# A change to a kernel

A Trainium2 kernel in raw Bass for eight cores. Each change is traced through the code before it is run; then its result is given, and at the end why.

## The inputs

From the reference program:

~~~python
kernel_name = 'mk_recurrent_d1_jaxref_1024_19e06c'
def setup_inputs(seed: int = 0):
    np.random.seed(seed)
    _w = jnp.asarray
    def _L0_attn_setup():
        import jax, jax.numpy as jnp
        import numpy as np
        EMBED_DIM = 1024
        NUM_HEADS = 16
        CONTEXT = 250
        MAX_PERIOD = 10000.0
        HEAD_DIM = EMBED_DIM // NUM_HEADS
        def _apply_rope(q, k):
            B, H, T, D = q.shape
            ds = jnp.arange(D // 2, dtype=jnp.float32)
            freqs = jnp.exp(ds * (-np.log(MAX_PERIOD) * 2.0 / D))
            ts = jnp.arange(T, dtype=jnp.float32)
            ang = ts[:, None] * freqs[None, :]
            cos = jnp.cos(ang)
            sin = jnp.sin(ang)
            def rot(x):
                xr = x.reshape(B, H, T, D // 2, 2)
                xa, xb = (xr[..., 0], xr[..., 1])
                ya = xa * cos - xb * sin
                yb = xa * sin + xb * cos
                return jnp.stack([ya, yb], axis=-1).reshape(B, H, T, D)
            return (rot(q), rot(k))
        key = jax.random.key(seed)
        k1, k2, k3 = jax.random.split(key, 3)
        B, T = (2, 2048)
        query = jax.random.normal(k1, (B, T, EMBED_DIM), jnp.float32)
        in_proj_w = jax.random.normal(k2, (3 * EMBED_DIM, EMBED_DIM), jnp.float32) * EMBED_DIM ** (-0.5)
        out_proj_w = jax.random.normal(k3, (EMBED_DIM, EMBED_DIM), jnp.float32) * EMBED_DIM ** (-0.5)
        return {'query': query, 'in_proj_w': in_proj_w, 'out_proj_w': out_proj_w}
    _L0_attn_in = _L0_attn_setup()
    def _L0_ffn_setup():
        import jax, jax.numpy as jnp
        import numpy as np
        import math
        D_IN = 1024
        FEATURES = (4096, 4096, 1024)
        BATCH, SEQ = (8, 2048)
        def _conn_dense(kernel_bool, x):
            w = jnp.where(kernel_bool, jnp.float32(1.0), jnp.float32(-1.0))
            return x @ w
        key = jax.random.key(seed)
        kx, kk0, kk1, kk2 = jax.random.split(key, 4)
        x = jax.random.normal(kx, (BATCH, SEQ, D_IN), dtype=jnp.float32)
        k0 = jax.random.randint(kk0, (2 * D_IN, FEATURES[0]), 0, 2).astype(jnp.bool_)
        k1 = jax.random.randint(kk1, (FEATURES[0], FEATURES[1]), 0, 2).astype(jnp.bool_)
        k2 = jax.random.randint(kk2, (FEATURES[1], FEATURES[2]), 0, 2).astype(jnp.bool_)
        s0 = jnp.asarray(1.0 / math.sqrt(2 * D_IN), dtype=jnp.float32)
        s1 = jnp.asarray(1.0 / math.sqrt(FEATURES[0]), dtype=jnp.float32)
        s2 = jnp.asarray(1.0 / math.sqrt(FEATURES[1]), dtype=jnp.float32)
        return {'x': x, 'k0': k0, 'k1': k1, 'k2': k2, 's0': s0, 's1': s1, 's2': s2}
    _L0_ffn_in = _L0_ffn_setup()
    _d = {
        "L0_attn_query": _L0_attn_in["query"],
        "L0_attn_in_proj_w": _L0_attn_in["in_proj_w"],
        "L0_attn_out_proj_w": _L0_attn_in["out_proj_w"],
        "L0_ffn_k0": _L0_ffn_in["k0"],
        "L0_ffn_k1": _L0_ffn_in["k1"],
        "L0_ffn_k2": _L0_ffn_in["k2"],
        "L0_ffn_s0": _L0_ffn_in["s0"],
        "L0_ffn_s1": _L0_ffn_in["s1"],
        "L0_ffn_s2": _L0_ffn_in["s2"],
    }
    _x0 = _d["L0_attn_query"]
    _d["L0_attn_query"] = jax.random.normal(jax.random.fold_in(jax.random.key(seed), 1), (8, 2048, 1024), dtype=_x0.dtype)
    del _x0
    return _d
~~~

## The kernel

This version passes the check below. Parts that the changes do not touch are left out, as marked.

~~~python
import numpy as np
import ml_dtypes
import concourse.bass as bass
import concourse.mybir as mybir
from concourse.bass_utils import run_bass_kernel_spmd
F32 = mybir.dt.float32
F16 = mybir.dt.float16
BF16 = mybir.dt.bfloat16
F8 = mybir.dt.float8e4
U8 = mybir.dt.uint8
U16 = mybir.dt.uint16
U32 = mybir.dt.uint32
AF = mybir.ActivationFunctionType
ALU = mybir.AluOpType
T_SEQ = 2048
DM = 1024
NB = 4
# ... lines 18 to 24 stand in the diff
LEFT = {1: "a11", 2: "a12", 3: "s4", 4: "a22", 5: "a21", 6: "s2", 7: "s3"}
BANK = {1: 0, 2: 0, 6: 1, 7: 1, 4: 1, 5: 2, 3: 2}
RAW = {1: 0, 2: 2, 3: 3}
TSUM = {5: 0, 6: 1, 7: 2, 4: 3}
# ... lines 29 to 41 left out
def build_nc():
# ... lines 43 to 57 left out
    dw2 = nc.dram_tensor("w2s", [4, 2, 128, 4096], U8, kind="Internal")
    dwb = nc.dram_tensor("wps", [16, 128, 2048], BF16, kind="Internal")
    def sbuf(name, shape, dtype):
        return nc.alloc_sbuf_tensor(name, shape, dtype)
    def at(name, shape, dtype, base, off):
        return nc.alloc_sbuf_tensor_at(name, shape, dtype, offset=nc.lookup_mloc(base).addr + off)
# ... lines 64 to 70 stand in the diff
    vv = [sbuf(f"v{i}", [128, 1024], BF16) for i in range(6)]
    att = sbuf("att", [128, 24 * 1024], U8)
    xb = sbuf("xb", [128, 1024], F32)
    xr = sbuf("xr", [128, 1024], F16)
# ... lines 75 to 80 stand in the diff
    mng = sbuf("mng", [128, 8], F32)
    sums = sbuf("sums", [128, 8], F32)
    rec = sbuf("rec", [128, 8], F32)
    eps, fin, sg, sab = small[:, 0:1], small[:, 1:2], small[:, 2:5], small[:, 5:8]
    sc = small[:, 8:11]
    ident = at("ident", [128, 128], F16, s2[0], 0)
# ... lines 87 to 89 left out
    first = [at(f"first{i}", [128, 4096], U8, h2, i * 8192 + 4096) for i in range(4)]
    Tb = [at(f"T{i}", [128, 768], F32, att, i * 3072) for i in range(2)]
# ... lines 92 to 99 left out
    ps = [nc.alloc_psum_tensor(f"ps{i}", [128, 512], F32) for i in range(8)]
    def sem(name):
        return nc.alloc_semaphore(name)
# ... lines 103 to 119 left out
    s_w2b = sem("dma_w2_T4_store")
    s_Q = [sem(f"dma_Q{i}") for i in range(4)]
    s_ob = [sem(f"dma_ob{i}") for i in range(4)]
    s_out = [sem(f"dma_out{i}") for i in range(4)]
# ... lines 124 to 129 stand in the diff
    p_v = sem("pe_v")
    p_sc = sem("pe_scores")
    p_av = sem("pe_av")
    p_xT = sem("pe_xT")
    p_op = sem("pe_outproj")
    a_f0 = sem("act_f0")
    a_s1 = sem("act_s1")
    a_c11 = sem("act_c11")
    a_r22 = sem("act_c22")
    a_r21 = sem("act_c21")
    a_r12 = sem("act_c12")
# ... lines 141 to 143 left out
    a_av = sem("act_av")
# ... lines 145 to 147 left out
    a_t2 = sem("act_T2")
    a_t4 = sem("act_T4")
    a_t2w = sem("act_w2_T2")
    a_t4w = sem("act_w2_T4")
    d_s2 = sem("dve_s2")
    d_s3 = sem("dve_s3")
    d_c22 = sem("dve_c22")
    d_c21 = sem("dve_c21")
    d_c12 = sem("dve_c12")
    v_h1 = sem("dve_h1_sums")
# ... lines 158 to 163 left out
    v_conv = sem("dve_conv")
# ... lines 165 to 167 left out
    v_t1 = sem("dve_T1")
    v_t3 = sem("dve_T3")
    v_y = sem("dve_block0_B21")
    v_c11 = sem("dve_block0_B11")
    v_c22 = sem("dve_block0_B22")
# ... lines 173 to 186 left out
        swmask += [2 * i + 1, 2 * i]
    def wg(b, g):
        return 10 * b + g
    def wg2(b, c):
# ... lines 191 to 196 stand in the diff
    ring_loads = [0] * 8
    def ring_add(key, slot):
        ring_loads[slot] += 1
        ring[key] = (slot, ring_loads[slot])
# ... lines 201 to 206 left out
    K2_SLOT = {(0, 0): 0, (0, 1): 1, (1, 0): 2, (2, 0): 3, (1, 1): 4, (2, 1): 5, (3, 0): 6, (3, 1): 7}
    for (qi, i), slot in K2_SLOT.items():
        ring_add(("k2", qi, i), slot)
    ring_seq = []
# ... lines 211 to 219 stand in the diff
    for n, key in enumerate(ring_seq):
        ring_add(key, n % 8)
    def ring_wait(e, key):
        slot, count = ring[key]
        e.wait_ge(s_F[slot], 16 * count)
    def ring_tile(key):
# ... lines 226 to 235 stand in the diff
                    conv_no[("f2", b, m, i)] = len(conv_no) + 1
    def wp_tile(kind, j):
        return j % 2 if kind == "qk" else 2 + j % 2
# ... lines 239 to 269 left out
    def x3_tile(g):
        return first[0] if g == 0 else ringP[g % 2]
    def x2_tile(g):
        return first[1] if g == 0 else ringP[2]
    def y_tile(g):
        return first[2] if g == 0 else ringP[3]
    def quad(h, name):
        return h[:, QUAD[name] * 4096:(QUAD[name] + 1) * 4096]
# ... lines 278 to 284 left out
    def ring_key_free(key):
# ... lines 286 to 300 left out
        if kind == "k2":
# ... lines 302 to 304 left out
            if qi == 1:
                return [(p_w, f2_done(0, 1, 7)), (s_w2a, 16 * 2)]
            if qi == 2:
                return [(p_w, f2_done(0, 1, 4)), (s_w2b, 16 * 2)]
            return [(p_w, f2_done(0, 1, 3))]
# ... lines 310 to 316 stand in the diff
        def _(e):
            held = {}
            def load(key, src):
                slot, _n = ring[key]
                for s, val in held.get(slot, []):
                    e.wait_ge(s, val)
                e.dma_start(ringF[slot][:], src).then_inc(s_F[slot], 16)
                held[slot] = ring_key_free(key)
            def load_seq(n):
                key = ring_seq[n]
                if key[0] == "d":
                    if key[1] == 1:
                        e.wait_ge(s_dst[key[2] % 4], 16 * 2)
                    load(key, dw0.ap()[key[2]])
                elif key[0] == "f1":
                    _k, b, g, m = key
                    if m in RAW:
                        load(key, dk1.ap()[g, RAW[m]])
                    else:
                        load(key, dw1.ap()[g, TSUM[m]])
                else:
                    _k, b, m, i = key
                    if m in RAW:
                        load(key, dk2.ap()[RAW[m], i])
                    else:
                        load(key, dw2.ap()[TSUM[m], i])
            def load_r(g, qi):
                load(("r", g, qi), dk1.ap()[g, qi])
            def prob_transpose(b, s):
                c, h = divmod(s, 2)
                e.wait_ge(v_p, 32 * b + 2 * s + 2)
                if 8 * b + c >= 2:
# ... lines 349 to 354 stand in the diff
                dst = xn[:].rearrange("p (c n) -> p c n", c=8)[:, :, j * 128:(j + 1) * 128]
                e.dma_start_transpose(dst, xr[:]).then_inc(s_xT, 16)
            def load_q(b, kind, j):
# ... lines 358 to 379 left out
            def load_tables(b):
                if b:
                    e.wait_ge(a_av, 8 * b)
                cols = slice(b * 512, (b + 1) * 512)
                e.dma_start(cosb[:], dcos.ap()[:, cols]).then_inc(s_tab, 16)
                e.dma_start(sinb[:], dsin.ap()[:, cols]).then_inc(s_tab, 16)
# ... lines 386 to 403 left out
            for b in range(NB):
                base = 78 * (b - 1)
                if b:
                    load_seq(base + 8)
                    load_seq(base + 9)
                    for r in range(8):
                        if r in (1, 2, 3, 5, 6, 7):
                            load_seq(base + 8 + [0, 2, 3, 4, 0, 5, 6, 7][r])
                        if b >= 2 and r < 6 or 4 <= r < 6:
                            load_q(b, "qk", r + 2)
                        if r == 5:
                            load_q(b, "v", 2)
# ... lines 416 to 426 stand in the diff
                        elif pos == 5 and g + 2 < 8:
                            load_r(g + 2, 1)
                        elif pos == 6 and g + 2 < 8:
                            load_r(g + 2, 2)
                        elif pos == 0 and 1 <= g < 7:
# ... lines 432 to 462 left out
            for n in range(8):
                tt, fh = out_tile(NB - 1, n)
                e.wait_ge(v_out, 8 * (NB - 1) + n + 1)
                rows = slice((NB - 1) * 512 + tt * 128, (NB - 1) * 512 + (tt + 1) * 128)
                e.dma_start(dout.ap()[rows, fh * 512:fh * 512 + 512], ob[n % 4][:]).then_inc(s_fin[n % 4], 16)
            for i in range(4):
                e.wait_ge(s_out[i], 16 * 2 * (NB - 1))
                e.wait_ge(s_fin[i], 16 * 2)
        @block.gpsimd
        def _(e):
# ... lines 473 to 629 left out
        def _(e):
            bank_free = {}
            def wait_bank(bk):
                if bk in bank_free:
                    e.wait_ge(*bank_free[bk])
            def ln_transposes(t):
# ... lines 636 to 639 left out
                src = xr0 if t % 2 else xr
                for c in range(8):
                    ins = e.transpose(ps[bk][:].bitcast(F16)[:, c * 128:(c + 1) * 128],
# ... lines 643 to 645 left out
            def f0_unit(b, g, u):
# ... lines 647 to 652 left out
                else:
                    key = ("d", b, g)
                    ring_wait(e, key)
                w = ring_tile(key)[:].bitcast(F8)
                for kc in range(8):
                    col = (u * 8 + kc) * 128
                    ins = e.matmul(ps[bk][:], w[:, col:col + 128], xn[:, kc * 512:kc * 512 + 512],
                                   start=kc == 0, stop=kc == 7)
                ins.then_inc(p_f0, 1)
# ... lines 662 to 671 left out
            def qk_unit(b, g, isk):
# ... lines 673 to 676 left out
                for kc in range(8):
                    col = (isk * 8 + kc) * 128
                    ins = e.matmul(ps[bk][:], w[:, col:col + 128], xn[:, kc * 512:kc * 512 + 512],
                                   start=kc == 0, stop=kc == 7)
                ins.then_inc(p_qk, 1)
                bank_free[bk] = (v_rope, 16 * b + 2 * g + isk + 1)
            def v_unit(b, g):
# ... lines 684 to 688 left out
                for kc in range(8):
                    w = ringP[wp_tile("v", 2 * half + kc // 4)][:].bitcast(BF16)
                    ins = e.matmul(ps[bk][:], xn[:, kc * 512 + tt * 128:kc * 512 + tt * 128 + 128],
                                   w[:, kc % 4 * 512:kc % 4 * 512 + 512], start=kc == 0, stop=kc == 7)
                ins.then_inc(p_v, 1)
                bank_free[bk] = (a_v, 8 * b + g + 1)
            def scores(b, s):
                c = s // 2
                e.wait_ge(v_rope, 16 * b + 2 * c + 2)
                for j in range(2):
                    i = 2 * (s % 2) + j
# ... lines 700 to 706 stand in the diff
                                       qT[o:o + 64, c * 512 + i * 128:c * 512 + i * 128 + 128],
                                       kT[o:o + 64, c * 768 + i * 128 + f:c * 768 + i * 128 + 384],
                                       start=True, stop=True)
                        ins.then_inc(p_sc, 1)
                        bank_free[bk] = (v_ttr, 2 * n + hh + 1)
            def attend(b, c):
                if c == 0:
# ... lines 714 to 720 stand in the diff
                        kt = 4 * b + i - 2 + o // 128
# ... lines 722 to 748 stand in the diff
                if g == 0:
                    if m == 1:
                        e.wait_ge(a_f0, 32 * b + 30)
                    if m == 6:
                        e.wait_ge(v_h1, 8 * b + 8)
                if m == 2:
                    e.wait_ge(a_s1, w_no + 1)
                elif m == 7:
                    e.wait_ge(d_s2, w_no + 1)
                elif m == 4:
                    e.wait_ge(d_s3, w_no + 1)
                elif m == 3:
                    e.wait_ge(d_c22, w_no + 1)
                w = w[:].bitcast(F8)
                a = quad(h1, LEFT[m])
                fresh = m in (1, 6, 5)
                for fc in range(2):
                    for kc in range(16):
                        col = (fc * 16 + kc) * 128
                        ins = e.matmul(ps[bk][:, fc * 256:fc * 256 + 256], w[:, col:col + 128],
                                       a[:, kc * 256:kc * 256 + 256],
                                       start=fresh and fc == 0 and kc == 0, stop=fc == 1 and kc == 15,
                                       skip_group_check=True)
                ins.then_inc(p_w, 1)
                if m == 2:
                    bank_free[0] = (a_c11, w_no + 1)
                elif m == 4:
                    bank_free[1] = (d_c21, w_no + 1)
                elif m == 3:
                    bank_free[2] = (d_c12, w_no + 1)
            def product2(b, c, m):
                w_no = wg2(b, c)
# ... lines 781 to 794 stand in the diff
                elif m == 7:
                    e.wait_ge(d_s2, w_no + 1)
                elif m == 4:
                    e.wait_ge(d_s3, w_no + 1)
                elif m == 3:
                    e.wait_ge(d_c22, w_no + 1)
                a = quad(h2, LEFT[m]) if m in (1, 2, 4, 5) else quad(h1, {6: "a12", 7: "a11", 3: "a22"}[m])
                fresh = m in (1, 6, 5)
                for kc in range(16):
# ... lines 804 to 815 left out
                    else:
                        key = ("f2", b, m, i)
                        if kc % 8 == 0 and c == 0:
                            if m in RAW:
                                e.wait_ge(v_conv, conv_no[key])
                            else:
                                ring_wait(e, key)
                        w = ring_tile(key)[:].bitcast(F8)
                    ins = e.matmul(ps[bk][:], a[:, kc * 256 + c * 128:kc * 256 + c * 128 + 128],
                                   w[:, kc % 8 * 512:kc % 8 * 512 + 512], start=fresh and kc == 0, stop=kc == 15,
                                   skip_group_check=True)
                ins.then_inc(p_w, 1)
# ... lines 828 to 833 left out
            def outproj(b, n):
                tt, fh = out_tile(b, n)
                bk = 6 + n % 2
                if n == 0:
                    e.wait_ge(a_av, 8 * b + 8)
# ... lines 839 to 841 left out
                for c in range(8):
                    w = ringP[WO_TILE[2 * fh + c // 4]][:].bitcast(BF16)
                    ins = e.matmul(ps[bk][:], qT[:, c * 512 + tt * 128:c * 512 + tt * 128 + 128],
                                   w[:, c % 4 * 512:c % 4 * 512 + 512], start=c == 0, stop=c == 7)
                ins.then_inc(p_op, 1)
# ... lines 847 to 851 left out
            for b in range(NB):
# ... lines 853 to 863 left out
                for t in range(56):
                    g, pos = divmod(t, 7)
                    if t % 3 == 0 and t // 3 < 16:
# ... lines 867 to 873 stand in the diff
                    product2(b, k % 2, F2_ORDERS[b][k // 2])
        @block.scalar
        def _(e):
            def ln_inv(t):
# ... lines 878 to 881 left out
                e.activation(lnst[:, o + 15:o + 16], lnst[:, o + 14:o + 15], AF.Exp, scale=-0.5).then_inc(a_inv, 1)
            def ln_evict(t):
                e.wait_ge(p_xT, t + 1)
                dst = xn[:].rearrange("p (c n) -> p c n", c=8)[:, :, t * 128:(t + 1) * 128]
                src = ps[7 - t % 2][:].bitcast(F16).rearrange("p (c n) -> p c n", c=8)
                e.copy(dst, src).then_inc(a_xT, 1)
            def cast(b, n):
# ... lines 889 to 900 left out
                e.copy(ringP[t][:].bitcast(BF16), stage[n % 4][:]).then_inc(a_cast, 1)
            def f0_evict(b, g, u):
# ... lines 903 to 905 left out
                dst = h1[:, 0:16384].rearrange("p (kh th kc n) -> p kh th kc n", kh=2, th=2, kc=16)[:, kh, :, 2 * g + fc]
                e.activation(dst, ps[k % 3][:].rearrange("p (th n) -> p th n", th=2), AF.Relu,
                             scale=sg[:, 0:1]).then_inc(a_f0, 1)
            def exps(b, s, j):
# ... lines 910 to 914 left out
                for hh in range(2):
                    e.wait_ge(v_ttr, 2 * n + hh + 1)
                    dst = Pb[s % 2][:, (2 * j + hh) * 384 + f:(2 * j + hh) * 384 + 384]
                    src = Tb[n % 2][:, hh * 384 + f:hh * 384 + 384]
                    col = 2 * (n % 4) + hh
                    e.activation(dst, src, AF.Exp, bias=mng[:, col:col + 1], scale=-1.0,
# ... lines 921 to 929 stand in the diff
                if m == 1:
                    e.wait_ge(p_w, f1_done(b, g, 1))
                    if w_no >= 2:
                        e.wait_ge(a_r21, w_no - 1)
                    e.copy(s1[par][:], ps[0][:]).then_inc(a_s1, 1)
                elif m == 2:
                    e.wait_ge(p_w, f1_done(b, g, 2))
                    e.activation(h2_part("a11", g), ps[0][:], AF.Relu, scale=sg[:, 1:2]).then_inc(a_c11, 1)
                elif m == 5:
                    e.wait_ge(d_c22, w_no + 1)
                    e.activation(h2_part("a22", g), s3[par][:], AF.Relu, scale=sg[:, 1:2]).then_inc(a_r22, 1)
                elif m == 4:
                    e.wait_ge(d_c21, w_no + 1)
                    e.activation(h2_part("a21", g), s1[par][:], AF.Relu, scale=sg[:, 1:2]).then_inc(a_r21, 1)
                elif m == 3:
                    e.wait_ge(d_c12, w_no + 1)
                    e.activation(h2_part("a12", g), s2[par][:], AF.Relu, scale=sg[:, 1:2]).then_inc(a_r12, 1)
            def t_cast(g, which, half):
                cols = slice(half * 2048, half * 2048 + 2048)
                if which == 2:
                    t, s, bias, scale = x2_tile(g), a_t2, 3.0, -2.0
                else:
                    t, s, bias, scale = ring_tile(("r", g, 2)), a_t4, -4.0, 2.0
# ... lines 953 to 955 left out
            def silu(b, m, c, src):
# ... lines 957 to 961 left out
                e.activation(gb[n % 2][:], src, AF.Silu, scale=fin[:]).then_inc(s, 1)
            def w2_cast(which, i):
                if which == 2:
                    w, s, bias, scale = quad(h1, "s4")[:, i * 2048:(i + 1) * 2048].bitcast(U8), a_t2w, 3.0, -2.0
                else:
                    w, s, bias, scale = ring_tile(("k2", 2, i))[:], a_t4w, -4.0, 2.0
                e.wait_ge(v_x4w, i + 1)
                e.activation(w.bitcast(F8), w, AF.Copy, bias=bias, scale=scale, saturate=False).then_inc(s, 1)
# ... lines 970 to 976 left out
            for b in range(NB):
                done = 0
                for kind, r, j in phase_a():
                    if kind == "f":
                        f0_evict(b, j // 4, j % 4)
                    if kind == "v":
                        e.wait_ge(p_v, 8 * b + j + 1)
                        half, tt = divmod(j, 4)
                        e.copy(vv[(4 * b + tt) % 6][:, half * 512:half * 512 + 512],
                               ps[5 + j % 2][:]).then_inc(a_v, 1)
                    if done < min(WP_CASTS[r], 12 if b == 0 else KEPT0 if b == 1 else 0) and (r >= 0 or j >= 4):
                        cast(b, done)
                        done += 1
                if b == 0:
# ... lines 991 to 997 stand in the diff
                    if s < 16 and r < 2:
                        exps(b, s, r)
                    if t % 6 == 3 and t >= 9:
# ... lines 1001 to 1004 left out
                    if b == 0 and g < 8:
                        if pos < 2:
                            t_cast(g, 4, pos)
                        elif g + 1 < 8:
                            if pos in (4, 5):
                                t_cast(g + 1, 2, pos - 4)
                for k in range(14):
                    m, c = F2_ORDERS[b][k // 2], k % 2
                    w_no = wg2(b, c)
# ... lines 1014 to 1019 stand in the diff
                        silu(b, 2, c, ps[3 * c][:])
                    elif m == 7:
                        e.wait_ge(d_c22, w_no + 1)
                        silu(b, 7, c, s3[c][:])
                    elif m == 4:
                        e.wait_ge(d_c21, w_no + 1)
                        silu(b, 4, c, s1[c][:])
                    elif m == 3:
                        e.wait_ge(d_c12, w_no + 1)
# ... lines 1029 to 1032 left out
        def _(e):
            own = 0
            def mark(ins):
                nonlocal own
                ins.then_inc(v_own, 1)
# ... lines 1038 to 1049 left out
            def ln_norm(t, buf):
                o = 16 * (t % 2)
                e.wait_ge(a_inv, t + 1)
                dst = xr
                if t < 4:
                    if t >= 2:
                        e.wait_ge(p_xT, t - 1)
                    if t % 2:
                        dst = xr0
# ... lines 1059 to 1064 left out
            def diff(dst, plus2, minus, done):
                mark(e.tensor_tensor(dst.bitcast(U16), plus2.bitcast(U16), minus.bitcast(U16), op=ALU.subtract))
                settle()
                e.tensor_scalar(dst.bitcast(U32), dst.bitcast(U32), 6, None,
                                op0=ALU.logical_shift_left).then_inc(done, 1)
# ... lines 1070 to 1082 left out
            def conv(key):
                if key not in conv_no:
                    return
                ring_wait(e, key)
                w = ring_tile(key)[:].bitcast(U32)
                signs(w, w, v_conv)
            def wsum(g, q):
# ... lines 1090 to 1121 left out
                elif q == 3:
                    ring_wait(e, ("r", g, 2))
# ... lines 1124 to 1127 left out
                    if g >= 2:
                        e.wait_ge(p_w, f1_done(0, g - 1, 2))
                    signs(y.bitcast(U32), r[2].bitcast(U32), v_y)
                    e.wait_ge(v_y, g + 1)
# ... lines 1132 to 1135 left out
                elif q == 5:
# ... lines 1137 to 1139 left out
                    else:
                        e.wait_ge(v_t1, g + 1)
# ... lines 1142 to 1144 left out
            def rope(b, g, isk):
                n = 16 * b + 2 * g + isk
                dst = kT[:, g * 768 + 256:g * 768 + 768] if isk else qT[:, g * 512:(g + 1) * 512]
                bank = ps[3 + isk]
# ... lines 1149 to 1157 left out
                e.tensor_add(dst, tr[:], sw[:]).then_inc(v_rope, 1)
            def h1_sums(b, g):
                cols = slice(g * 512, (g + 1) * 512)
                a11, a21, a12, a22, t2, t3, t4 = [quad(h1, n)[:, cols]
                                                  for n in ("a11", "a21", "a12", "a22", "s2", "s3", "s4")]
                e.wait_ge(a_f0, 32 * b + 4 * g + 4)
                if b == 1 and g == 0:
                    e.wait_ge(s_w2, 16 * 4)
                mark(e.tensor_sub(t3, a11, a21))
                settle()
                mark(e.tensor_add(a21, a21, a22))
                settle()
                mark(e.tensor_sub(t2, a21, a11))
# ... lines 1171 to 1190 stand in the diff
                    settle()
                    e.tensor_add(a21[:, cols], a21[:, cols], a22[:, cols]).then_inc(v_h2, 1)
# ... lines 1193 to 1201 stand in the diff
                if m == 6:
                    e.wait_ge(a_s1, w_no + 1)
                    if w_no >= 2:
                        e.wait_ge(a_r12, w_no - 1)
                    e.tensor_add(s2[par][:], s1[par][:], ps[bk + 1][:]).then_inc(d_s2, 1)
                elif m == 7:
                    if w_no >= 2:
                        e.wait_ge(a_r22, w_no - 1)
                    e.tensor_add(s3[par][:], s1[par][:], ps[bk + 1][:]).then_inc(d_s3, 1)
                elif m == 5:
                    e.wait_ge(d_s3, w_no + 1)
                    e.tensor_sub(s3[par][:], s3[par][:], ps[bk + 2][:]).then_inc(d_c22, 1)
                elif m == 4:
                    e.tensor_add(s1[par][:], s1[par][:], ps[bk + 1][:]).then_inc(d_c21, 1)
                elif m == 3:
                    e.tensor_sub(s2[par][:], s2[par][:], ps[bk + 2][:]).then_inc(d_c12, 1)
            def rowmax(b, s, j):
                i = 2 * (s % 2) + j
                n = 32 * b + 2 * s + j
                f = first_col(b, i)
                if n >= 2:
                    e.wait_ge(a_exp, 2 * n - 2)
# ... lines 1224 to 1230 stand in the diff
                i = 2 * (s % 2) + j
                n = 32 * b + 2 * s + j
                f = first_col(b, i)
                e.wait_ge(a_exp, 2 * n + 2)
                cc = slice(2 * (n % 4), 2 * (n % 4) + 2)
                mark(e.reciprocal(rec[:, cc], sums[:, cc]))
                settle()
                for hh in range(2):
                    pr = Pb[s % 2][:, (2 * j + hh) * 384 + f:(2 * j + hh) * 384 + 384]
                    col = 2 * (n % 4) + hh
                    ins = e.tensor_scalar_mul(pr, pr, rec[:, col:col + 1])
                ins.then_inc(v_p, 1)
            def finish(b, n):
# ... lines 1244 to 1247 left out
                e.tensor_mul(gb[n % 2][:], gb[n % 2][:], ps[6 + n % 2][:]).then_inc(v_mul, 1)
# ... lines 1249 to 1251 left out
            def w2_raw(qi, i, area, m):
                e.wait_ge(p_w, f1_done(0, 7, m))
                ring_wait(e, ("k2", qi, i))
# ... lines 1255 to 1257 left out
            def w2_t1(i):
                r11, r12 = ring_tile(("k2", 0, i))[:], ring_tile(("k2", 1, i))[:]
                ring_wait(e, ("k2", 1, i))
# ... lines 1261 to 1264 left out
                e.wait_ge(p_w, f1_done(0, 7, 7))
                e.tensor_scalar(quad(h1, "s3")[:, i * 2048:(i + 1) * 2048].bitcast(U32), r11.bitcast(U32), 6, None,
                                op0=ALU.logical_shift_left).then_inc(v_t1w, 1)
            def w2_x(i):
                r11, r12, r21, r22 = [ring_tile(("k2", qi, i))[:] for qi in range(4)]
                x2 = quad(h1, "s4")[:, i * 2048:(i + 1) * 2048]
                ring_wait(e, ("k2", 3, i))
                e.wait_ge(p_w, f1_done(0, 7, 3))
# ... lines 1273 to 1300 left out
            e.tensor_scalar_mul(sg[:, 1:2], sg[:, 1:2], H2_SCALE).then_inc(v_scal, 1)
            conv0(0)
            for b in range(NB):
# ... lines 1304 to 1307 left out
                for r in range(8):
# ... lines 1309 to 1313 left out
                    rope(b, r, 1)
                    if b == 0 and r >= 5:
                        for q in {5: (1,), 6: (2,), 7: (5, 3)}[r]:
# ... lines 1317 to 1322 stand in the diff
                else:
                    for i in range(4):
# ... lines 1325 to 1331 stand in the diff
                    s, r = divmod(t, 3)
                    if s < 16:
                        if r < 2:
                            rowmax(b, s, r)
                        if r > 0:
                            scale_p(b, s, r - 1)
                    if b == 0:
                        if t < 2:
# ... lines 1340 to 1347 stand in the diff
                    for j in range(4):
                        n = 4 * (b + 1) + j
                        if b + 1 < NB and t == LN_SLOT[j]:
                            ln_stat(n, xb, s_x, 16 * (n - 3))
                        if b + 1 < NB and t == LN_SLOT[j] + 2:
# ... lines 1353 to 1359 left out
                    if b == 0 and t == 52:
                        w2_raw(0, 0, "s2", 6)
                        w2_raw(0, 1, "s2", 6).then_inc(v_b2, 1)
                    if b == 0 and t == 54:
                        w2_raw(2, 0, "a21", 5).then_inc(v_b2, 1)
# ... lines 1365 to 1371 stand in the diff
                    w2_x(0)
                    w2_x(1)
# ... lines 1374 to 1389 stand in the diff
                        combine(b, w_no, m, 3 * c, f2_done(b, c, m))
                    if m in OUTPUT_OF:
                        finish(b, 2 * OUTPUTS[b].index(OUTPUT_OF[m]) + c)
                    if b and k % 2 == 0 and k >= 4 and k + 4 < 14 and F2_ORDERS[b][k // 2 + 2] in RAW:
# ... lines 1394 to 1441 left out
~~~

## The check

Each version is built for the chip and then run in the instruction-level simulator with its race detector on. The run must end, and the outputs must be finite and agree with the reference within bounds. A version can fail by a data race, a semaphore race, a deadlock, NaN or inf, wrong values, a read of memory that it has not written, or a refusal by the build. The simulator fills memory that was never written with NaN and refuses most reads of bytes that still belong to an earlier tile.

## Change 1, to the kernel above

~~~diff
--- before.py
+++ after.py
@@ -18,7 +18,10 @@
 NEG_BIG = -1.0e30
 H2_SCALE = 2.0 ** -10
 F1_ORDER = [1, 6, 2, 7, 5, 4, 3]
-F2_ORDERS = [[1, 2, 5, 6, 7, 4, 3]] * (NB - 1) + [[1, 5, 6, 7, 4, 3, 2]]
+FT_ORDER = [1, 2, 6, 7, 4, 5, 3]
+FT_OUT = {2: "c11", 4: "c21", 5: "c22", 3: "c12"}
+QUAD_OF = {"c11": "a11", "c21": "a21", "c22": "a22", "c12": "a12"}
+F2_ORDERS = [[1, 2, 5, 6, 7, 4, 3]] + [[1, 5, 2, 6, 7, 4, 3]] * (NB - 2) + [[1, 5, 6, 7, 4, 3, 2]]
 OUTPUTS = [["c11", "c22", "c21", "c12"]] * (NB - 1) + [["c22", "c21", "c12", "c11"]]
 OUTPUT_OF = {2: "c11", 7: "c22", 4: "c21", 3: "c12"}
 QUAD = dict(a11=0, a21=1, a12=2, a22=3, s2=4, s3=5, s4=6)
@@ -64,7 +67,8 @@
     xn = sbuf("xn", [128, 8 * 512], F16)
     h1 = sbuf("h1", [128, 7 * 4096], F16)
     h2 = sbuf("h2", [128, 4 * 4096], F16)
-    ringF = [sbuf(f"ringF{i}", [128, 4096], U8) for i in range(8)]
+    ringA = sbuf("ringA", [128, 8 * 4096], U8)
+    ringF = [ringA[:, i * 4096:(i + 1) * 4096] for i in range(8)]
     ringP = [sbuf(f"ringP{i}", [128, 4096], U8) for i in range(4)]
     qT = sbuf("qT", [128, 8 * 512], BF16)
     kT = sbuf("kT", [128, 8 * 768], BF16)
@@ -75,6 +79,9 @@
     s1 = [sbuf(f"s1_{i}", [128, 512], F32) for i in range(2)]
     s2 = [sbuf(f"s2_{i}", [128, 512], F32) for i in range(2)]
     s3 = [sbuf(f"s3_{i}", [128, 512], F32) for i in range(2)]
+    s1h = [at(f"s1h_{i}", [128, 512], F16, s1[i], 0) for i in range(2)]
+    s2h = [at(f"s2h_{i}", [128, 512], F16, s2[i], 0) for i in range(2)]
+    s3h = [at(f"s3h_{i}", [128, 512], F16, s3[i], 0) for i in range(2)]
     mask = sbuf("mask", [128, 384], F32)
     small = sbuf("small", [128, 11], F32)
     lnst = sbuf("lnst", [128, 2 * 16], F32)
@@ -124,6 +131,7 @@
     s_fin = [sem(f"dma_last_out{i}") for i in range(4)]
     s_pt = [[sem(f"dma_probT{i}_{h}") for h in range(2)] for i in range(2)]
     s_xT = sem("dma_xT")
+    s_hT = {q: [sem(f"dma_h2T_{q}_{c}") for c in range(2)] for q in ("c11", "c21", "c22", "c12")}
     p_f0 = sem("pe_f0")
     p_w = sem("pe_product")
     p_qk = sem("pe_qk")
@@ -191,6 +199,22 @@
         return 10 * b + 8 + c
     def f1_done(b, g, m):
         return 7 * wg(b, g) + F1_ORDER.index(m) + 1
+    def ft_done(b, G, m, c):
+        return 70 * b + 14 * G + 2 * FT_ORDER.index(m) + c + 1
+    def ft_unit(t):
+        G, u = divmod(t, 14)
+        return G, FT_ORDER[u // 2], u % 2
+    def ft_bank(G, m, c):
+        return 2 * ((G + (m in (6, 7, 4))) % 2) + c
+    def av_bank(b, c):
+        if b == 0:
+            return 7
+        G, u = divmod(6 * c + 9, 14)
+        return ft_bank(G, 1 if 4 <= u < 10 else 6, 1)
+    def hT_done(b, G, q, c):
+        return s_hT[q][c], 16 * (4 * (b - 1) + G + 1)
+    def score_bank(b, j, hh):
+        return (4 if b else 3) + 2 * j + hh
     def f2_done(b, c, m):
         return 7 * wg2(b, 0) + 2 * F2_ORDERS[b].index(m) + c + 1
     ring = {}
@@ -211,9 +235,10 @@
     for b in range(1, NB):
         for g in range(8):
             ring_seq.append(("d", b, g))
-        for g in range(8):
-            for m in F1_ORDER:
-                ring_seq.append(("f1", b, g, m))
+        for G in range(4):
+            for m in FT_ORDER:
+                for i in range(2):
+                    ring_seq.append(("f1", b, 2 * G + i, m))
         for m in F2_ORDERS[b]:
             for i in range(2):
                 ring_seq.append(("f2", b, m, i))
@@ -226,10 +251,11 @@
         return ringF[ring[key][0]]
     conv_no = {}
     for b in range(1, NB):
-        for g in range(8):
-            for m in F1_ORDER:
+        for G in range(4):
+            for m in FT_ORDER:
                 if m in RAW:
-                    conv_no[("f1", b, g, m)] = len(conv_no) + 1
+                    for i in range(2):
+                        conv_no[("f1", b, 2 * G + i, m)] = len(conv_no) + 1
         for m in F2_ORDERS[b]:
             if m in RAW:
                 for i in range(2):
@@ -310,7 +336,8 @@
         if kind == "d":
             return [(p_f0, 32 * key[1] + 4 * key[2] + 4)]
         if kind == "f1":
-            return [(p_w, f1_done(*key[1:]))]
+            _k, b, g, m = key
+            return [(p_w, ft_done(b, g // 2, m, 1))]
         return [(p_w, f2_done(key[1], 1, key[2]))]
     with nc.Block() as block:
         @block.sync
@@ -349,6 +376,16 @@
                     e.wait_ge(p_av, 8 * b + c - 1)
                 dst = PT[c % 2][:, h * 1536:(h + 1) * 1536].rearrange("p (n t) -> p n t", n=12)
                 e.dma_start_transpose(dst, Pb[s % 2][:]).then_inc(s_pt[c % 2][h], 16)
+            def h2_transpose(b, t):
+                G, m, c = ft_unit(t)
+                if m not in FT_OUT:
+                    return
+                q = FT_OUT[m]
+                w_no = wg(b, 2 * G + c)
+                e.wait_ge({"c11": a_c11, "c21": a_r21, "c22": a_r22, "c12": a_r12}[q], w_no + 1)
+                src = {"c11": s3h, "c21": s1h, "c22": s3h, "c12": s2h}[q][c]
+                dst = quad(h2, QUAD_OF[q]).rearrange("p (k n) -> p k n", k=16)
+                e.dma_start_transpose(dst[:, 4 * G:4 * G + 4, c * 128:c * 128 + 128], src[:]).then_inc(s_hT[q][c], 16)
             def xn_transpose(t):
                 e.wait_ge(v_xn, t + 1)
                 j = t % 4
@@ -416,11 +453,14 @@
                             load_q(b, "v", 3)
                     for j in range(4):
                         load_q(b, "wo", j)
-                for t in range(57):
+                for t in range(58 if b else 57):
                     g, pos = divmod(t, 7)
                     if b:
-                        if t:
-                            load_seq(base + 15 + t)
+                        if t >= 2:
+                            h2_transpose(b, t - 2)
+                            if t % 2 == 0:
+                                load_seq(base + 14 + t)
+                                load_seq(base + 15 + t)
                     elif g < 8:
                         if pos == 1 and g + 2 < 8:
                             load_r(g + 2, 0)
@@ -700,7 +740,7 @@
                     n = 32 * b + 2 * s + j
                     f = first_col(b, i)
                     for hh in range(2):
-                        bk = 3 + 2 * j + hh
+                        bk = score_bank(b, j, hh)
                         wait_bank(bk)
                         o = hh * 64
                         ins = e.matmul(ps[bk][:, f:384],
@@ -714,7 +754,8 @@
                     e.wait_ge(a_v, 8 * b + 8)
                 for h in range(2):
                     e.wait_ge(*pt_done(b, 2 * c + h))
-                wait_bank(7)
+                bk = av_bank(b, c)
+                wait_bank(bk)
                 for i in range(4):
                     f = first_col(b, i)
                     for o in range(f, 384, 128):
@@ -722,27 +763,62 @@
                         for hh in range(2):
                             h = 2 * c + hh
                             blk = (i * 2 + hh) * 384 + o
-                            ins = e.matmul(ps[7][hh * 64:hh * 64 + 64, i * 128:(i + 1) * 128],
+                            ins = e.matmul(ps[bk][hh * 64:hh * 64 + 64, i * 128:(i + 1) * 128],
                                            vv[kt % 6][:, h * 64:h * 64 + 64],
                                            PT[c % 2][:, blk:blk + 128], start=o == f, stop=o == 256)
                 ins.then_inc(p_av, 1)
-                bank_free[7] = (a_av, 8 * b + c + 1)
-            def product(b, g, m):
+                bank_free[bk] = (a_av, 8 * b + c + 1)
+            def unit(b, t):
+                G, m, c = ft_unit(t)
+                w_no = wg(b, 2 * G + c)
+                bk = ft_bank(G, m, c)
+                fresh = m in (1, 6, 5)
+                if c == 0:
+                    for i in range(2):
+                        key = ("f1", b, 2 * G + i, m)
+                        if m in RAW:
+                            e.wait_ge(v_conv, conv_no[key])
+                        else:
+                            ring_wait(e, key)
+                if fresh:
+                    wait_bank(bk)
+                if G == 0 and c == 0:
+                    if m == 1:
+                        e.wait_ge(a_f0, 32 * b + 30)
+                    elif m == 2:
+                        e.wait_ge(a_f0, 32 * b + 32)
+                    elif m == 6:
+                        e.wait_ge(v_h1, 8 * b + 8)
+                if m == 2:
+                    e.wait_ge(a_s1, w_no + 1)
+                elif m == 7:
+                    e.wait_ge(d_s2, w_no + 1)
+                elif m == 4:
+                    e.wait_ge(d_s3, w_no + 1)
+                elif m == 3:
+                    e.wait_ge(d_c22, w_no + 1)
+                slot = ring[("f1", b, 2 * G, m)][0]
+                w = ringA[:, slot * 4096:slot * 4096 + 8192].bitcast(F8).rearrange("p (j k n) -> p j k n", j=4, k=16)
+                a = quad(h1, LEFT[m])
+                for kc in range(16):
+                    ins = e.matmul(ps[bk][:], a[:, kc * 256 + c * 128:kc * 256 + c * 128 + 128], w[:, :, kc, :],
+                                   start=fresh and kc == 0, stop=kc == 15, skip_group_check=True)
+                ins.then_inc(p_w, 1)
+                if m == 2:
+                    bank_free[bk] = (a_c11, w_no + 1)
+                elif m == 4:
+                    bank_free[bk] = (d_c21, w_no + 1)
+                elif m == 3:
+                    bank_free[bk] = (d_c12, w_no + 1)
+            def product(g, m):
+                b = 0
                 w_no = wg(b, g)
-                if b == 0:
-                    if m in (6, 4):
-                        e.wait_ge(a_t2 if m == 6 else a_t4, 2 * g + 2)
-                    else:
-                        e.wait_ge({1: v_c11, 2: v_y, 7: v_t3, 5: v_t1, 3: v_c22}[m], g + 1)
-                    w = {1: first[3] if g == 0 else ring_tile(("r", g, 0)), 2: y_tile(g), 3: ring_tile(("r", g, 3)),
-                         4: ring_tile(("r", g, 2)), 5: ring_tile(("r", g, 1)), 6: x2_tile(g), 7: x3_tile(g)}[m]
-                else:
-                    key = ("f1", b, g, m)
-                    if m in RAW:
-                        e.wait_ge(v_conv, conv_no[key])
-                    else:
-                        ring_wait(e, key)
-                    w = ring_tile(key)
+                if m in (6, 4):
+                    e.wait_ge(a_t2 if m == 6 else a_t4, 2 * g + 2)
+                else:
+                    e.wait_ge({1: v_c11, 2: v_y, 7: v_t3, 5: v_t1, 3: v_c22}[m], g + 1)
+                w = {1: first[3] if g == 0 else ring_tile(("r", g, 0)), 2: y_tile(g), 3: ring_tile(("r", g, 3)),
+                     4: ring_tile(("r", g, 2)), 5: ring_tile(("r", g, 1)), 6: x2_tile(g), 7: x3_tile(g)}[m]
                 bk = BANK[m]
                 if m in (1, 6, 5):
                     wait_bank(bk)
@@ -781,14 +857,16 @@
                 bk = 3 * c + BANK[m]
                 if m in (1, 6, 5):
                     wait_bank(bk)
+                if b and m in (1, 2, 4):
+                    e.wait_ge(*hT_done(b, 3, {1: "c11", 2: "c12", 4: "c22"}[m], c))
                 if c == 0:
-                    if m == 1:
+                    if b == 0 and m == 1:
                         e.wait_ge(a_c11, wg(b, 7) + 1)
-                    elif m == 2:
+                    elif b == 0 and m == 2:
                         e.wait_ge(a_r12, wg(b, 7) + 1)
-                    elif m == 4:
+                    elif b == 0 and m == 4:
                         e.wait_ge(a_r22, wg(b, 7) + 1)
-                    else:
+                    elif m in (5, 6, 7, 3):
                         e.wait_ge(v_h2, 4 * b + {5: 1, 6: 2, 7: 3, 3: 4}[m])
                 if m == 2:
                     e.wait_ge(a_s1, w_no + 1)
@@ -867,7 +945,10 @@
                         scores(b, t // 3)
                     if t % 6 == 3 and t >= 9:
                         attend(b, (t - 9) // 6)
-                    product(b, g, F1_ORDER[pos])
+                    if b == 0:
+                        product(g, F1_ORDER[pos])
+                    else:
+                        unit(b, t)
                 for k in range(14):
                     for n in OP_BEFORE[b].get(k, []):
                         outproj(b, n)
@@ -921,9 +1002,32 @@
                                  accum_out=sums[:, col:col + 1]).then_inc(a_exp, 1)
             def av_evict(b, c):
                 e.wait_ge(p_av, 8 * b + c + 1)
-                e.copy(qT[:, c * 512:(c + 1) * 512], ps[7][:]).then_inc(a_av, 1)
+                e.copy(qT[:, c * 512:(c + 1) * 512], ps[av_bank(b, c)][:]).then_inc(a_av, 1)
             def h2_part(name, g):
                 return quad(h2, name)[:, g * 512:(g + 1) * 512]
+            def ft_evict(b, t):
+                G, m, c = ft_unit(t)
+                w_no = wg(b, 2 * G + c)
+                if m == 1:
+                    e.wait_ge(p_w, ft_done(b, G, 1, c))
+                    e.wait_ge(a_r21, w_no - 1)
+                    if G:
+                        e.wait_ge(*hT_done(b, G - 1, "c21", c))
+                    e.copy(s1[c][:], ps[ft_bank(G, 1, c)][:]).then_inc(a_s1, 1)
+                elif m == 2:
+                    e.wait_ge(p_w, ft_done(b, G, 2, c))
+                    if G:
+                        e.wait_ge(*hT_done(b, G - 1, "c22", c))
+                    e.activation(s3h[c][:], ps[ft_bank(G, 2, c)][:], AF.Relu, scale=sg[:, 1:2]).then_inc(a_c11, 1)
+                elif m == 4:
+                    e.wait_ge(d_c21, w_no + 1)
+                    e.activation(s1h[c][:], s1[c][:], AF.Relu, scale=sg[:, 1:2]).then_inc(a_r21, 1)
+                elif m == 5:
+                    e.wait_ge(d_c22, w_no + 1)
+                    e.activation(s3h[c][:], s3[c][:], AF.Relu, scale=sg[:, 1:2]).then_inc(a_r22, 1)
+                elif m == 3:
+                    e.wait_ge(d_c12, w_no + 1)
+                    e.activation(s2h[c][:], s2[c][:], AF.Relu, scale=sg[:, 1:2]).then_inc(a_r12, 1)
             def f1_evict(b, g, m):
                 w_no = wg(b, g)
                 par = w_no % 2
@@ -991,7 +1095,9 @@
                     t_cast(0, 2, 0)
                     t_cast(0, 2, 1)
                 for t in range(57):
-                    if t:
+                    if t and b:
+                        ft_evict(b, t - 1)
+                    elif t:
                         f1_evict(b, (t - 1) // 7, F1_ORDER[(t - 1) % 7])
                     g, pos = divmod(t, 7)
                     s, r = divmod(t, 3)
@@ -1014,6 +1120,8 @@
                     if m == 1:
                         e.wait_ge(p_w, f2_done(b, c, 1))
                         e.wait_ge(a_r21, w_no - 1)
+                        if b:
+                            e.wait_ge(*hT_done(b, 3, "c21", c))
                         e.copy(s1[c][:], ps[3 * c][:]).then_inc(a_s1, 1)
                     elif m == 2:
                         e.wait_ge(p_w, f2_done(b, c, 2))
@@ -1171,20 +1279,28 @@
                 settle()
                 e.tensor_sub(t4, t2, a12).then_inc(v_h1, 1)
             def h2_sums(part, b):
-                cols = slice(0, 7 * 512) if part < 3 else slice(7 * 512, 4096)
+                n = 6 if b else 7
+                cols = slice(0, n * 512) if part < 3 else slice(n * 512, 4096)
                 a11, a21, a12, a22 = [quad(h2, n) for n in ("a11", "a21", "a12", "a22")]
                 t2, t3, t4 = [quad(h1, n) for n in ("a12", "a11", "a22")]
-                for s in (a_c11, a_r21, a_r22):
-                    e.wait_ge(s, wg(b, 6 + part // 3) + 1)
+                def done(m):
+                    return ft_done(b, 3, m, 1) if b else f1_done(b, 7, m)
+                if b == 0:
+                    for s in (a_c11, a_r21, a_r22):
+                        e.wait_ge(s, wg(b, 6 + part // 3) + 1)
+                else:
+                    for q in ("c11", "c21", "c22"):
+                        for c in range(2):
+                            e.wait_ge(*hT_done(b, 2 + part // 3, q, c))
                 if part == 0:
-                    e.wait_ge(p_w, f1_done(b, 7, 1))
+                    e.wait_ge(p_w, done(1))
                     mark(e.tensor_sub(t3[:, cols], a11[:, cols], a21[:, cols]))
                 elif part == 1:
                     settle()
                     mark(e.tensor_add(a21[:, cols], a21[:, cols], a22[:, cols]))
                 elif part == 2:
                     settle()
-                    e.wait_ge(p_w, f1_done(b, 7, 2))
+                    e.wait_ge(p_w, done(2))
                     mark(e.tensor_sub(t2[:, cols], a21[:, cols], a11[:, cols]))
                 else:
                     mark(e.tensor_sub(t3[:, cols], a11[:, cols], a21[:, cols]))
@@ -1193,9 +1309,22 @@
                     e.wait_ge(v_h2, 4 * b + 1)
                     e.tensor_sub(t2[:, cols], a21[:, cols], a11[:, cols]).then_inc(v_h2, 2)
                     e.wait_ge(v_h2, 4 * b + 3)
-                    e.wait_ge(a_r12, wg(b, 7) + 1)
-                    e.wait_ge(p_w, f1_done(b, 7, 4))
+                    if b == 0:
+                        e.wait_ge(a_r12, wg(b, 7) + 1)
+                    else:
+                        for c in range(2):
+                            e.wait_ge(*hT_done(b, 3, "c12", c))
+                    e.wait_ge(p_w, done(4))
                     e.tensor_sub(t4, t2, a12).then_inc(v_h2, 1)
+            def ft_combine(b, t):
+                G, m, c = ft_unit(t)
+                if m in (6, 7, 4, 5, 3):
+                    if m == 6 and G:
+                        e.wait_ge(*hT_done(b, G - 1, "c12", c))
+                    elif m == 7:
+                        e.wait_ge(*hT_done(b, G, "c11", c))
+                    bank = ft_bank(G, m, c)
+                    combine(b, wg(b, 2 * G + c), m, bank - {6: 1, 7: 1, 4: 1, 5: 2, 3: 2}[m], ft_done(b, G, m, c))
             def combine(b, w_no, m, bk, done):
                 par = w_no % 2
                 e.wait_ge(p_w, done)
@@ -1224,7 +1353,8 @@
                 for hh in range(2):
                     e.wait_ge(p_sc, 2 * n + hh + 1)
                     col = 2 * (n % 4) + hh
-                    e.tensor_tensor_reduce(Tb[n % 2][:, hh * 384 + f:hh * 384 + 384], ps[3 + 2 * j + hh][:, f:384],
+                    e.tensor_tensor_reduce(Tb[n % 2][:, hh * 384 + f:hh * 384 + 384],
+                                           ps[score_bank(b, j, hh)][:, f:384],
                                            mask[:, f:384], scale=-0.125, scalar=3.0e38, op0=ALU.add,
                                            op1=ALU.min, accum_out=mng[:, col:col + 1]).then_inc(v_ttr, 1)
             def scale_p(b, s, j):
@@ -1317,6 +1447,7 @@
                             wsum(0, q)
                 if b:
                     conv(("f1", b, 0, 1))
+                    conv(("f1", b, 1, 1))
                 h1_sums(b, 7)
                 if b == 0:
                     e.wait_ge(s_mask, 16)
@@ -1325,7 +1456,9 @@
                         e.wait_ge(s_out[i], 16 * 2 * b)
                 for t in range(56):
                     g, pos = divmod(t, 7)
-                    if t:
+                    if t and b:
+                        ft_combine(b, t - 1)
+                    elif t:
                         pg, pm = (t - 1) // 7, F1_ORDER[(t - 1) % 7]
                         if pm in (6, 7, 5, 4, 3):
                             combine(b, wg(b, pg), pm, 0, f1_done(b, pg, pm))
@@ -1340,8 +1473,9 @@
                             wsum(0, 4 + 2 * t)
                         if g + 1 < 8 and pos:
                             wsum(g + 1, pos)
-                    elif t < 55:
-                        conv(("f1", b, (t + 1) // 7, F1_ORDER[(t + 1) % 7]))
+                    elif t < 54:
+                        G, m, _c = ft_unit(t + 2 - t % 2)
+                        conv(("f1", b, 2 * G + t % 2, m))
                     if b and t == 54:
                         for i in range(2):
                             conv(("f2", b, 1, i))
@@ -1365,7 +1499,10 @@
                         w2_t1(0)
                     if b == 0 and t == 55:
                         w2_t1(1)
-                combine(b, wg(b, 7), 3, 0, f1_done(b, 7, 3))
+                if b == 0:
+                    combine(b, wg(b, 7), 3, 0, f1_done(b, 7, 3))
+                else:
+                    ft_combine(b, 55)
                 if b == 0:
                     w2_raw(2, 1, "a21", 5).then_inc(v_b2, 1)
                     h2_sums(3, b)
@@ -1374,16 +1511,20 @@
                     w2_t3(0)
                     w2_t3(1)
                 else:
-                    if F2_ORDERS[b][1] == 2:
+                    h2_sums(3, b)
+                    if 2 in F2_ORDERS[b][:3]:
                         for i in range(2):
                             conv(("f2", b, 2, i))
-                    h2_sums(3, b)
                 for k in range(14):
                     m, c = F2_ORDERS[b][k // 2], k % 2
                     w_no = wg2(b, c)
                     if m == 6:
+                        if b:
+                            e.wait_ge(*hT_done(b, 3, "c12", c))
                         combine(b, w_no, 6, 3 * c, f2_done(b, c, 6))
                     elif m == 7:
+                        if b:
+                            e.wait_ge(*hT_done(b, 3, "c22", c))
                         combine(b, w_no, 7, 3 * c, f2_done(b, c, 7))
                         combine(b, w_no, 5, 3 * c, f2_done(b, c, 5))
                     elif m in (4, 3):
~~~

### Trace

1. Hunks in order.
- Constants: `FT_ORDER`, output maps; `F2_ORDERS` for b=1,2 becomes [1,5,2,6,7,4,3].
- `ringA` replaces eight ring tensors; `ringF[i]` are slices.
- `s1h`, `s2h`, `s3h` alias the first 1024 bytes of `s1`, `s2`, `s3`.
- Eight semaphores `s_hT`.
- Helpers for counts and banks; ring and `conv_no` follow pairs.
- Sync: `h2_transpose`, paired loads, 58 trips.
- PE: `score_bank`, `av_bank`, `unit`; `product` only for b=0; new waits in `product2`.
- ACT: `ft_evict`, moved av read.
- DVE: `h2_sums` split, `ft_combine`, paired `conv`, f2 waits.

2. Are the two tiles of a pair adjacent? `w = ringA[:, slot * 4096:slot * 4096 + 8192]` needs an even slot. A block holds 8+56+14 = 78 keys and `base = 78 * (b - 1)`. The f1 keys start at 8, 86 and 164, so at slots 0, 6 and 4. Pairs always start even; slot 6 covers 6 and 7. It fits.

3. Do the loads cover the sequence? The prologue gives base+8 to base+15. Then t=2 loads 16,17; t=30 loads 44,45; t=56 loads 70,71. The former loop ended at base+71 too. At even t the reused slot belongs to pair t/2-1, released by `ft_done(b, g // 2, m, 1)`, unit t-1; the new pair is used at unit t+6. No cycle there.

4. `p_w` counts: 56 units per block, last `ft_done(b,3,3,1)` = 70b+42+13+1 = 70b+56, and f2 begins after 70b+56. Agreed.

5. Operands of `unit`. The weight tile's columns were (fc*16+kc)*128, so "(j k n)" gives j = 2i+fc, and the moving operand is [128,4,128], 512 columns. The stationary is 128 tokens of F16; `product2` pairs F16 stationary with F8 moving already. The output fills one 2 KiB bank. Its pattern is 2-D against a 3-D moving one, with equal element counts; the Trainium skill does not say that the dimensions must match. A small doubt remains with the builder.

6. Accumulation. G=0: m=1,2 in banks 0,1; 6,7,4 in 2,3; 5,3 in 0,1. G=1 is swapped. m=2 adds onto m=1 only after `a_s1`; m=7 after `d_s2`; m=4 after `d_s3`; m=3 after `d_c22`. Fresh m=5 in bank 0 waits `a_c11` through `bank_free`; G=1's m=1 in banks 2,3 waits `d_c21`; its m=6 in bank 0 waits `d_c12`. `combine` with bank 0 receives -1 or -2 and adds 1 or 2, giving 0. The sums s1+6+7+4, s3-5 and s2-(5+3) are unchanged by moving 4 before 5.

7. DVE formerly had `e.wait_ge(d_s3, ...)` for m=5 between m=7's read of s1 and m=4's write. Is m=4 loose now? Its `p_w` wait covers it: PE's m=4 itself waited for `d_s3`.

8. Does attend collide? c=0, t=9: u=9, bank 1, last released by m=2's `a_c11`; the next user, unit 11, waits `a_av`. c=1, t=15: G=1,u=1, bank 1, after unit 13's `d_c12`; next is unit 19. c=3, t=27: bank 1, after m=4's `d_c21`; next unit 29. c=6, t=45: bank 1, next unit 47. c=7, t=51: bank 3, next unit 53. Every one is between groups, and `bank_free[bk]` carries both edges. ACT's condition at t=9, 15, 27 precedes those units. Scores sit in 4 to 7, away from units. The line by which `outproj` waits for 6 and 7 is left out.

9. The staging aliases. w_no = 10b+2G+c, so parity equals c. s3h: ACT m=2 writes c11; DVE m=7 overwrites after `hT_done(b, G, "c11", c)`; ACT m=5 writes c22; next G's m=2 waits c22 of G-1. s1: next m=1 waits c21. s2: next m=6 waits c12. At the boundary f2's m=1, m=6 and m=7 wait for c21, c12, c22 of G=3. For G=0 the former readers are the silus of b-1, earlier on ACT's strict FIFO and reached through `a_f0` and `p_w`; s2 is guarded by `a_r12`. The chain has no gap.

10. In-place `e.activation(s1h[c][:], s1[c][:], ...)`: element i is read at byte 4i and written at 2i. No write reaches a later element's source in an ascending stream. The skill's overlap hazard concerns VectorE's two-port modes; this is ScalarE, whose streaming it describes as one element per cycle.

11. Transpose layout: source [128 tokens, 512], destination chunks 4G to 4G+3, columns c*128. Old part g wrote chunks 2g+fc, and 4G+j = 2(2G+i)+fc, the same place. Source dtype is F16 and 256-byte chunks are 32-byte aligned. The Trainium skill warns that two transposing streams in flight corrupt each other; the printed transposes are all on the sync queue, so one stream. Each (q,c) semaphore gets 4 per block, and `16 * (4 * (b - 1) + G + 1)` matches. Successive transposes on one of them are separated by step 9's waits, so no count mixes two in flight.

12. Who reads h2 after the DMA? `product2` waits per c for m=1,2,4 on c11, c12, c22 of G=3. `h2_sums` parts 0 to 2 use 6*512 = 3072 columns, precisely G 0 to 2, and wait with G=2; part 3 waits G=3 and c12 for both c. DVE's writes to h1 wait `done(1)`, `done(2)`, `done(4)`, the last readers of a11, a12, a22. `v_h2` still rises 4 per block. Old h2 readers finish before PE reaches these units.

13. DVE conversion order: prologue m=1 twice; t=0,1 take unit 2's pair; t=12,13 take G=1,m=1; t=52,53 take unit 54. f2 m=1 follows at t=54, m=2 after `h2_sums(3, b)`, m=3 at k=8. For b=3, m=3 at k=6 and m=2 at k=8. All match `conv_no`. The m=2 tiles base+68,69 load at t=54.

14. Deadlock by the sync queue? DVE t=14G+7 needs c11 from sync t=14G+4, which needs ACT t=14G+3 and unit 14G+3. ACT's m=1 at t=15 needs c21 from sync t=10; DVE m=6 at t=19 needs sync t=14. The tail c12 transposes go at t=56,57, after ACT's `ft_evict(55)`, which needs only `ft_combine(b, 55)`, ahead of `h2_sums(3)`. Probability transposes' places are left out; the slack is three trips.

15. f2 order for b=1,2: m=2 now at k=4. m=5 opens bank 2 or 5, separate from 0 or 3, and its combine still follows 7. `OP_BEFORE` is left out; an outproj(2) placed no later than k=4 would wait on a finish that needs product k=4. Nothing printed shows that.

16. Weighing: no printed line yields a fault. The riskiest access is s3h, shared by c11, s3 and c22, closed by `e.wait_ge(*hT_done(b, G, "c11", c))`. Left-over risk lies in the unseen outproj placement and the builder's view of the 3-D moving operand. The forecast is a pass.

Verdict before the run: it passes the check (chance of passing: 77 in 100).

### Result

The version passed the check. It also gave the right result on a Trainium2 chip.

## Why change 1 passed

A near version read memory that it had not written, or went out of bounds:

~~~text
RuntimeError: Attempt to read data for sbuf tensor ringA (id: 9) accessed memory that's potentially conflicting with
  - ringF0_43 (line 66, 
~~~

From that version to this one:

~~~diff
--- before.py
+++ after.py
@@ -69,5 +69,5 @@
     h2 = sbuf("h2", [128, 4 * 4096], F16)
     ringA = sbuf("ringA", [128, 8 * 4096], U8)
-    ringF = [at(f"ringF{i}", [128, 4096], U8, ringA, i * 4096) for i in range(8)]
+    ringF = [ringA[:, i * 4096:(i + 1) * 4096] for i in range(8)]
     ringP = [sbuf(f"ringP{i}", [128, 4096], U8) for i in range(4)]
     qT = sbuf("qT", [128, 8 * 512], BF16)
~~~

The weak place is the new wide read in `unit`: `ringA[:, slot * 4096:slot * 4096 + 8192]` takes two slots that two DMAs filled through `ringF[slot][:]`. It is right only if the slots are adjacent and the bytes belong to the tensor being read.

Adjacency holds. A block has 8+56+14 = 78 keys, so the f1 keys start at 8, 86 and 164, slots 0, 6 and 4. Every pair starts on an even slot, and slot 6 ends at 7.

Ownership holds through `ringF = [ringA[:, i * 4096:(i + 1) * 4096] for i in range(8)]`. Loads, conversions and matmuls all touch one tensor.

The near version made each slot its own tensor over `ringA`, with `at(f"ringF{i}", ...)`. Slots were then filled as `ringF0` and its neighbours, and a read as `ringA` was refused as conflicting with `ringF0_43`. The message does not name the instruction; `unit`'s matmul is likely, being the printed reader of `ringA`. The deciding rule comes from the check's text and the message: most reads of bytes that still belong to another tensor are refused, and this one was.

`at` remains for `s1h`, `s2h` and `s3h`. There each read uses the name that last wrote: `h2_transpose` reads `s1h` after ACT wrote `s1h`, and `s1` is rewritten before `s1` is read. The near version on a chip: not run.

The trace in hindsight. The forecast was right, but partly for incomplete reasons. Step 2 settled adjacent slots and step 9 the order on the staging tiles. No step asked under which name the bytes of `ringA` are written before `unit` reads them; step 1 only noted that "`ringF[i]` are slices", the line that decides the near version.

Step 14 is false in "needs ACT t=14G+3 and unit 14G+3": sync at t=14G+4 calls `h2_transpose(b, t - 2)`, so unit 14G+2 is needed. Its conclusion survives.

Steps 8, 9, 14 and 15 lean on left-out lines (outproj's bank wait, `silu`, the probability transposes, `OP_BEFORE`). The pass settles for the simulated run the doubts of steps 5 and 15: the builder took the 3-D moving operand, and no deadlock arose. The chip run gave the right result.

To carry over. When separate buffers are merged so that one instruction can read across several, check that whatever last wrote those bytes before the read reached them through the tensor that is read: slices of it, not tensors overlaid at its address. Check too that the slots read together are always adjacent.
